# A change to a kernel

A Trainium2 kernel in raw Bass. Each change is traced through the code before it is run; then its result is given, and at the end why.

## The inputs

The reference program's inputs, by name, type and shape:

~~~text
L0_attn_x: float32 [4, 512, 128]
L0_attn_qkv_w: float32 [384, 128]
L0_attn_proj_w: float32 [128, 128]
L0_attn_proj_b: float32 [128]
L0_attn_slopes: float32 [16]
L0_ffn_w1_w: float32 [512, 128]
L0_ffn_w1_s: float32 [512]
L0_ffn_w2_w: float32 [512, 128]
L0_ffn_w2_s: float32 [512]
L0_ffn_h1_w: float32 [512, 512]
L0_ffn_h1_s: float32 [512]
L0_ffn_h2_w: float32 [512, 512]
L0_ffn_h2_s: float32 [512]
L0_ffn_w3_w: float32 [128, 512]
L0_ffn_w3_s: float32 [128]
L1_attn_ln_w: float32 [128]
L1_attn_ln_b: float32 [128]
L1_attn_proj_W: float32 [128, 128]
L1_attn_proj_b: float32 [128]
L1_attn_fconv_W: float32 [128, 128]
L1_attn_fconv_b: float32 [128]
L1_attn_bconv_W: float32 [128, 128]
L1_attn_bconv_b: float32 [128]
L1_attn_deltaBC_W: float32 [96, 128]
L1_attn_dt_W: float32 [128, 64]
L1_attn_dt_b: float32 [128]
L1_attn_A_log: float32 [128, 16]
L1_attn_D: float32 [128]
L1_ffn_w_router: float32 [8, 128]
L1_ffn_w_gate: float32 [256, 128]
L1_ffn_w_down: float32 [8, 128, 256]
L2_attn_Mq: float32 [128, 512]
L2_attn_Mk: float32 [128, 512]
L2_attn_Mv: float32 [128, 128]
L2_ffn_r1_w: float32 [64, 134]
L2_ffn_r1_b: float32 [64]
L2_ffn_r2_w: float32 [32, 64]
L2_ffn_w_up: float32 [32, 512, 128]
L2_ffn_w_down: float32 [32, 128, 256]
L2_ffn_a_up: float32 [16, 256, 128]
L2_ffn_a_down: float32 [16, 128, 128]
L3_attn_w_q: float32 [128, 128]
L3_attn_w_k: float32 [128, 128]
L3_attn_w_v: float32 [128, 128]
L3_attn_w_o: float32 [128, 128]
L3_ffn_gate_weight: float32 [8, 128]
L3_ffn_W1: float32 [8, 128, 512]
L3_ffn_b1: float32 [8, 512]
L3_ffn_W2: float32 [8, 512, 128]
L3_ffn_b2: float32 [8, 128]
L3_ffn_Ws1: float32 [128, 512]
L3_ffn_bs1: float32 [512]
L3_ffn_Ws2: float32 [512, 128]
L3_ffn_bs2: float32 [128]
~~~

## The kernel

This version passes the check below. Parts that the changes do not touch are left out, as marked.

~~~python
import concourse.bass as bass
from concourse import mybir
from contextlib import ExitStack
import numpy as np
F32 = mybir.dt.float32
BF16 = mybir.dt.bfloat16
I32 = mybir.dt.int32
U32 = mybir.dt.uint32
ALU = mybir.AluOpType
ACT = mybir.ActivationFunctionType
AX = mybir.AxisListType
B = 4
N = 512
T = B * N
C = 128
P = 128
TT = T // P
LN_EPS = 1e-5
START = 1
def cols(i, size=N):
    return bass.ds(i * size, size)
def spread(ap, size):
    return ap.unsqueeze(2).to_broadcast([ap.shape[0], ap.shape[1], size])
class Core:
# ... lines 25 to 29 left out
    def sb(self, ctx, name, shape, dt=F32):
        return ctx.enter_context(self.nc.sbuf_tensor(name, shape, dt))
    def ps(self, ctx, name, shape, dt=F32):
        return ctx.enter_context(self.nc.psum_tensor(name, shape, dt))
    def sem(self, name, software_dma=False):
        ctx = self.ctx if self.stage_ctx is None else self.stage_ctx
        handle = ctx.enter_context(self.nc.semaphore(name))
        if not software_dma:
            self.unstarted.append(handle)
        self.stage_sems.append(handle)
        return handle
# ... lines 41 to 57 left out
def layernorm_stage(core, xT, tag, out=None):
# ... lines 59 to 61 left out
    done = core.norms * B
    core.norms += 1
    with ExitStack() as mem:
# ... lines 65 to 72 left out
        def _(pe):
# ... lines 74 to 76 left out
            for i in range(B):
                pe.wait_ge(square_ready, START + done + i + 1)
# ... lines 79 to 81 left out
        def _(pool):
            for i in range(B):
                pool.wait_ge(centred_ready, START + done + i + 1)
# ... lines 85 to 87 left out
        def _(act):
            for i in range(B):
                act.wait_ge(var_ready, START + done + i + 1)
                nc.scalar.activation(logvar[:, cols(i)], var[:, cols(i)], ACT.Ln,
                                     bias=core.eps[:, 0:1]).then_inc(logvar_ready, 1)
                act.wait_ge(logvar_ready, START + done + i + 1)
# ... lines 94 to 96 left out
        def _(dve):
            for i in range(B):
                dve.wait_ge(mean_ready, START + done + i + 1)
                nc.vector.tensor_tensor(centred[:, cols(i)], xT[:, cols(i)], mean[:, cols(i)],
                                        ALU.subtract).then_inc(centred_ready, 1)
            for i in range(B):
                dve.wait_ge(rstd_ready, START + done + i + 1)
                nc.vector.tensor_tensor(out[:, cols(i)], centred[:, cols(i)], rstd[:, cols(i)], ALU.mult)
HEADS = 16
HD = C // HEADS
QT = N // P
KT = N // P
UNITS = HEADS * QT
Q_PARTS = (0, 0, 1, 1, 0, 2)
K_PARTS = (0, 1, 0, 1, 2, 0)
# ... lines 112 to 143 stand in the diff
    v_kept = core.sem(f"{tag}_v_kept")
    products = core.sem(f"{tag}_rope_products")
    rotated = core.sem(f"{tag}_rotated")
    high = core.sem(f"{tag}_high")
    rest = core.sem(f"{tag}_rest")
    middle = core.sem(f"{tag}_middle")
    low = core.sem(f"{tag}_low")
# ... lines 151 to 158 stand in the diff
        wqkv = core.sb(mem, f"{tag}_wqkv", [C, 5, C])
        rope = core.sb(mem, f"{tag}_rope", [C, 4, N])
        prod = core.sb(mem, f"{tag}_prod", [C, 2, 2, N])
        qk = core.sb(mem, f"{tag}_qk", [C, 2, 2, N])
        left = core.sb(mem, f"{tag}_left", [C, 2, 2, N])
        parts = core.sb(mem, f"{tag}_p", [C, 2, 2, 3, N], BF16)
        if alibi := bias is not None:
            window = core.sb(mem, f"{tag}_window", [P, WINDOW])
            slopes = core.sb(mem, f"{tag}_slopes", [P, HEADS])
            slope_parts = core.sb(mem, f"{tag}_slope_parts", [P, 3, HEADS])
            slope_part = core.sb(mem, f"{tag}_slope_part", [P, 3, HEADS], BF16)
            slope_rest = core.sb(mem, f"{tag}_slope_rest", [P, HEADS])
# ... lines 171 to 177 stand in the diff
        @block.sync
        def _(sp):
            sp.dma_start(wqkv[:, :, :], A[f"{tag}_wqkv"]).then_inc(w_loaded, 16)
            sp.dma_start(rope[:, :, :], A[f"{tag}_rope"]).then_inc(w_loaded, 16)
            sp.dma_start(wproj[:, :], A[f"{tag}_wproj"]).then_inc(w_loaded, 16)
            sp.dma_start(bproj[:, :], A[f"{tag}_bproj"]).then_inc(w_loaded, 16)
            if alibi:
                for dst, name in ((slopes[:, :], "slopes"), (which[:, :, :], "which"), (window[:, :], "window"),
                                  (pattern[:, :, :], "pattern"), (M["steps"][:, :], "steps")):
                    sp.dma_start(dst, A[f"{tag}_{name}"]).then_inc(slopes_loaded, 16)
            for i in range(B):
                for done, last_part in ((high, 0), (middle, 1), (low, 2)):
                    sp.wait_ge(done, START + i + 1)
                    for s in range(len(Q_PARTS)):
                        for a, part in enumerate((Q_PARTS[s], K_PARTS[s])):
# ... lines 193 to 203 stand in the diff
        def _(pe):
            pe.wait_ge(w_loaded, START + 16 * 4)
            for i in range(B):
                for n in range(4):
                    if i > 0:
                        pe.wait_ge(products, START + 4 * (i - 1) + n + 1)
                    nc.tensor.matmul(qk_ps[:, n, :], wqkv[:, n, :], xT[:, cols(i)],
                                     start=True, stop=True).then_inc(qk_ready, 1)
                if i > 0:
                    pe.wait_ge(v_kept, START + i)
                for t in range(KT):
                    at = (i * KT + t) * P
                    last = nc.tensor.matmul(v_ps[:, t, :], xT[:, at:at + P], wqkv[:, 4, :],
# ... lines 217 to 219 left out
        def _(act):
            def copy_middle(i):
                act.wait_ge(rest, START + i + 1)
                nc.scalar.activation(parts[:, i % 2, :, 1, :], left[:, i % 2, :, :], ACT.Copy).then_inc(middle, 1)
            if alibi:
                act.wait_ge(slopes_loaded, START + 16 * 5)
            for i in range(B):
                act.wait_ge(rotated, START + i + 1)
                if i > 1:
                    act.wait_ge(stored[i % 2], START + 16 * STORES * (i // 2))
                nc.scalar.activation(parts[:, i % 2, :, 0, :], qk[:, i % 2, :, :], ACT.Copy).then_inc(high, 1)
                act.wait_ge(v_ready, START + i + 1)
                nc.scalar.activation(v_all[:, i * KT:(i + 1) * KT, :], v_ps[:, :, :], ACT.Copy).then_inc(v_kept, 1)
                if i > 0:
                    copy_middle(i - 1)
                if alibi:
                    for h in range(i * PART_HEADS, (i + 1) * PART_HEADS):
                        nc.scalar.activation(bias[:, h, :], window[:, :], ACT.Copy, scale=slopes[:, h:h + 1])
            copy_middle(B - 1)
        @block.vector
        def _(dve):
            steps = [0]
            def then(instruction):
# ... lines 243 to 249 stand in the diff
                for n in range(3):
                    then(nc.vector.tensor_copy(slope_part[:, n, :], slope_rest[:, :]))
                    then(nc.vector.tensor_copy(slope_parts[:, n, :], slope_part[:, n, :]))
                    then(nc.vector.tensor_tensor(slope_rest[:, :], slope_rest[:, :], slope_parts[:, n, :],
                                                 ALU.subtract))
                for a in range(2):
                    then(nc.vector.tensor_scalar(factor[:, a, :], slope_parts[0:R, 0, :], which[:, a, 0:1],
                                                 which[:, a, 3:4], ALU.mult, ALU.add))
                    for n in (1, 2):
                        then(nc.vector.scalar_tensor_tensor(out=factor[:, a, :], in0=slope_parts[0:R, n, :],
                                                            scalar=which[:, a, n:n + 1], in1=factor[:, a, :],
                                                            op0=ALU.mult, op1=ALU.add))
            dve.wait_ge(w_loaded, START + 16 * 4)
            for i in range(B):
                if i > 0:
                    dve.wait_ge(rotated, START + i)
                for n in range(4):
                    dve.wait_ge(qk_ready, START + 4 * i + n + 1)
                    nc.vector.tensor_tensor(prod[:, n // 2, n % 2, :], qk_ps[:, n, :], rope[:, n, :],
                                            ALU.mult).then_inc(products, 1)
                dve.wait_ge(products, START + 4 * i + 4)
                if i > 1:
                    dve.wait_ge(rest, START + i - 1)
                nc.vector.tensor_tensor(qk[:, i % 2, :, :], prod[:, :, 0, :], prod[:, :, 1, :],
# ... lines 274 to 290 stand in the diff
                    pool.wait_ge(low, START + i - 1)
                nc.gpsimd.tensor_tensor(left[:, i % 2, :, :], qk[:, i % 2, :, :], parts[:, i % 2, :, 0, :],
                                        ALU.subtract).then_inc(rest, 1)
                if i > 0:
                    subtract_middle(i - 1)
                if alibi:
                    pool.wait_ge(slope_step, START + SLOPES_SPLIT)
                    for n in range(3):
                        for h in range(i * PART_HEADS, (i + 1) * PART_HEADS):
                            nc.gpsimd.tensor_scalar(M["slopes_diag"][:, n, h, :], core.ident[:, :],
                                                    slope_parts[:, n, h:h + 1], None, ALU.mult)
# ... lines 302 to 313 stand in the diff
    turn_read = core.sem(f"{tag}_turn_read")
# ... lines 315 to 325 stand in the diff
    tail_written = core.sem(f"{tag}_tail_written")
    tail_read = core.sem(f"{tag}_tail_read")
    inverse_ready = core.sem(f"{tag}_inverse")
# ... lines 329 to 336 stand in the diff
        probs = core.sb(mem, f"{tag}_probs_sb", [P, 4, 2, N])
        values = core.sb(mem, f"{tag}_values_sb", [P, GROUPS, N])
        inverse = core.sb(mem, f"{tag}_inv", [P, 2, HEADS])
        heads = core.sb(mem, f"{tag}_o", [P, QT, C])
        headsT = core.sb(mem, f"{tag}_oT", [C, N])
        biased = core.sb(mem, f"{tag}_biased", [P, 2, N]) if bias is not None else None
        spacer = core.sb(mem, f"{tag}_spacer", [1, U])
        s_ps = [core.ps(mem, f"{tag}_s_ps{n}", [P, N]) for n in range(2)]
        t_ps = [core.ps(mem, f"{tag}_t_ps{n}", [P, 2, N]) for n in range(2)]
# ... lines 346 to 348 left out
        def wait(engine, semaphore, value):
            if not isinstance(value, int) or value > 0:
                engine.wait_ge(semaphore, START + value)
        def has_scores(i):
            return not (isinstance(i, int) and i == B)
        def has_turned(i, g, lag=2):
            if isinstance(i, int):
                return 0 <= GROUPS * i + g - lag < GROUPS * B
            return True
        def before(i, g, lag):
            return (i, g - lag) if g >= lag else (i - 1, g - lag + GROUPS)
        def run(engine, body):
            body(0)
            with engine.Fori(1, B) as i:
                body(i)
# ... lines 364 to 373 stand in the diff
                    sp.wait_ge(least_split, START + k + 1)
                    for r in range(LEAST_ROWS):
                        sp.dma_start(qs[LEAST_AT + r:LEAST_AT + r + 1, g * GROUP:(g + 1) * GROUP, :]
                                     .rearrange("r h (t p) -> r (h t) p", p=P),
# ... lines 378 to 399 stand in the diff
                                      v_all[:, bass.ds(i * KT, KT), :].rearrange("p k (h d) -> p (k h) d", d=HD)) \
                    .then_inc(v_ready, 1)
        @block.tensor
        def _(pe):
            def scores(i, g, n):
                k = GROUPS * i + g
                h, t = g * GROUP + n // QT, n % QT
                if n == 0:
                    pe.wait_ge(stacks[g], START + (i + 1) * 16 * LOADS)
# ... lines 409 to 412 left out
                nc.tensor.matmul(s_ps[n % 2][:, :], qs[0:LEAST_AT, h, t * P:(t + 1) * P], ks[0:LEAST_AT, h, :],
                                 start=True, stop=True).then_inc(scores_ready, 1)
            def turn_least(i, g):
                pe.wait_ge(least_ready, START + U * (GROUPS * i + g + 1))
                nc.tensor.transpose(s_ps[1][0:U, 0:P], least[:, g % 2, :], core.ident[:, :]) \
                    .then_inc(least_turned, 1)
            def turned(i, g, n):
                k = GROUPS * i + g
# ... lines 421 to 428 stand in the diff
                last = nc.tensor.matmul(out[:, n % 2, :], ks[0:ROWS, h, t * P:(t + 1) * P], qs[0:ROWS, h, :],
                                        start=True, stop=bias is None)
                if bias is not None:
                    for r in range(3):
                        last = nc.tensor.matmul(out[:, n % 2, t * P:(t + 1) * P], M["slopes_diag"][:, r, h, :],
                                                M["steps"][:, :], start=False, stop=(r == 2))
                last.then_inc(turned_ready, 1)
            def sum_values(i, g, t, half):
                k = GROUPS * i + g
                queries = slice(half * N // 2, (half + 1) * N // 2)
# ... lines 439 to 442 left out
                for h in range(GROUP):
                    pair = 2 * t + h // 2
                    last = nc.tensor.matmul(o_ps[h * VPAD:(h + 1) * VPAD, queries], vpad[:, t, g * GROUP + h, :],
                                            probs[:, pair % 4, h % 2, queries],
                                            start=(t == 0 and half == 0), stop=(t == KT - 1 and half == 1))
                last.then_inc(values_ready, 1)
            def tail(i, use):
                wait(pe, tail_read, TAIL * i + use)
                if use < QT:
                    if use == 0:
                        pe.wait_ge(values_kept, START + GROUPS * (i + 1))
                    for g in range(GROUPS):
                        last = nc.tensor.transpose(tail_ps[:, g * P:(g + 1) * P], values[:, g, use * P:(use + 1) * P],
                                                   core.ident[:, :])
                elif use == QT:
                    for t in range(QT):
                        last = nc.tensor.transpose(tail_ps[:, t * P:(t + 1) * P], heads[:, t, :], core.ident[:, :])
                else:
                    last = nc.tensor.matmul(tail_ps[:, :], wproj[:, :], headsT[:, :], start=True, stop=True)
                last.then_inc(tail_written, 1)
            def steps(i):
                for g in range(GROUPS):
                    for n in range(U):
# ... lines 466 to 471 left out
                        if n in (1, 3) and has_turned(i, g, 3):
                            sum_values(*before(i, g, 3), KT - 1, n // 2)
# ... lines 474 to 481 left out
        def _(act):
            def exps(i, g, j):
                k = GROUPS * i + g
                wait(act, values_ready, 2 * (KT * k + j // 2 - 1))
# ... lines 486 to 488 left out
            def keep_values(i, g):
                k = GROUPS * i + g
                if g == 0:
                    wait(act, tail_written, TAIL * (i - 1) + QT)
                act.wait_ge(values_ready, START + 2 * KT * (k + 1))
                nc.scalar.activation(values[:, g, :], o_ps[:, :], ACT.Copy).then_inc(values_kept, 1)
            def steps(i):
                for g in range(GROUPS):
# ... lines 497 to 506 left out
        def _(dve):
            def least_of(i, g, n):
                k = GROUPS * i + g
                h, t = g * GROUP + n // QT, n % QT
                dve.wait_ge(scores_ready, START + U * k + n + 1)
                src = s_ps[n % 2][:, :]
                if bias is not None:
                    nc.vector.memset(spacer[:, n:n + 1], 0.0)
                    at = (QT - 1 - t) * P
                    nc.vector.tensor_tensor_reduce(
                        out=biased[:, n % 2, :], in0=src, in1=bias[:, h, at:at + N], scale=1.0, scalar=3.0e38,
# ... lines 518 to 521 left out
            def split_least(i, g, n):
                k = GROUPS * i + g
                src = s_ps[1][0:U, 0:P]
                part = [least_parts[:, g % 2, r, :] for r in range(LEAST_ROWS)]
                if n == 0:
                    dve.wait_ge(least_turned, START + k + 1)
                    nc.vector.tensor_copy(part[0], src).then_inc(split_step, 1)
                if n == 1:
                    dve.wait_ge(split_step, START + 2 * k + 1)
                    nc.vector.tensor_tensor(least_rest[:, :], src, part[0], ALU.subtract).then_inc(turn_read, 1)
                if n == 2:
                    dve.wait_ge(turn_read, START + k + 1)
                    nc.vector.tensor_copy(part[1], least_rest[:, :]).then_inc(split_step, 1)
                if n == 3:
                    dve.wait_ge(split_step, START + 2 * k + 2)
                    nc.vector.tensor_tensor(part[2], least_rest[:, :], part[1], ALU.subtract).then_inc(least_split, 1)
            def normalise(i, t):
                src = tail_ps[:, :].rearrange("p (h d) -> p h d", d=VPAD)
                dve.wait_ge(tail_written, START + TAIL * i + t + 1)
                nc.vector.reciprocal(inverse[:, t % 2, :], src[:, :, HD]).then_inc(inverse_ready, 1)
                dve.wait_ge(inverse_ready, START + QT * i + t + 1)
                nc.vector.tensor_tensor(heads[:, t, :].rearrange("p (h d) -> p h d", d=HD), src[:, :, 0:HD],
                                        spread(inverse[:, t % 2, :], HD), ALU.mult).then_inc(tail_read, 1)
            def add(i):
                dve.wait_ge(tail_written, START + TAIL * (i + 1))
                nc.vector.scalar_tensor_tensor(out=xT[:, cols(i)], in0=tail_ps[:, :], scalar=bproj[:, 0:1],
                                               in1=xT[:, cols(i)], op0=ALU.add, op1=ALU.add).then_inc(tail_read, 1)
            def steps(i):
                for g in range(GROUPS):
# ... lines 551 to 684 left out
DT_RANK = 64
BC = 2 * STATES
# ... lines 687 to 701 left out
def ssm_prepare(core, A, xn, delta, du, ud, z, bc_parts, decay, select):
# ... lines 703 to 723 left out
    with ExitStack() as mem:
# ... lines 725 to 736 left out
        middle = core.sb(mem, "s_middle_sb", [3 * BC, T], BF16)
# ... lines 738 to 741 left out
        def _(sp):
            for dst, name in ((wide[:, :, :], "wide"), (wdr[:, :], "wdr"), (wbc[:, :], "wbc"), (wdt[:, :], "wdt"),
                              (cst[:, :], "cst"), (alog[:, :], "alog"), (select[:, :, :], "select")):
                sp.dma_start(dst, A[f"s_{name}"]).then_inc(loaded, 16)
        @block.tensor
        def _(pe):
# ... lines 748 to 764 left out
            for r in range(BRANCHES):
                pe.wait_ge(left_ready, START + r + 1)
                rows = slice(r * DT_RANK, (r + 1) * DT_RANK)
                product(ps[r], wdt[rows, :], rank[rows, :], v_ps_ready)
        @block.scalar
        def _(act):
# ... lines 771 to 773 left out
            nc.scalar.activation(xp[:, :], ps[0][:, :], ACT.Identity, bias=cst[:, 2:3]).then_inc(xp_ready, 1)
            nc.scalar.activation(z[:, :], ps[0][:, :], ACT.Silu, bias=cst[:, 2:3]).then_inc(z_ready, 1)
            def softplus_terms(n):
                for r in range(BRANCHES):
                    src = ps[1 - r] if n == 0 else ps[r]
                    bias = cst[:, 3 + r:4 + r] if n == 0 else cst[:, 5:6]
# ... lines 780 to 782 left out
                    nc.scalar.activation(v[:, r, :], src[:, :], ACT.Identity, bias=bias).then_inc(v_kept, 1)
                    nc.scalar.activation(e[:, r, :], src[:, :], ACT.Abs, bias=bias).then_inc(abs_ready, 1)
# ... lines 785 to 787 left out
                nc.scalar.activation(e[:, :, :], e[:, :, :], ACT.Ln, bias=core.one[:, 0:1]).then_inc(log_ready, 1)
# ... lines 789 to 816 left out
        def _(pool):
# ... lines 818 to 821 left out
            for r in range(BRANCHES):
                pool.wait_ge(left_ready, START + r + 1)
                nc.gpsimd.tensor_copy(middle[:, :], left[:, :]).then_inc(middle_ready, 1)
                pool.wait_ge(middle_ready, START + 3 * r + 1)
                nc.gpsimd.tensor_copy(bc_parts[BC:2 * BC, r, :], middle[BC:2 * BC, :]).then_inc(middle_ready, 1)
                nc.gpsimd.tensor_tensor(bc_parts[2 * BC:3 * BC, r, :], left[2 * BC:3 * BC, :],
                                        middle[2 * BC:3 * BC, :], ALU.subtract).then_inc(middle_ready, 1)
                pool.wait_ge(middle_ready, START + 3 * r + 3)
def ssm_scan(core, xT, delta, du, ud, z, bc_parts, decay, select):
# ... lines 831 to 844 left out
    with ExitStack() as mem:
# ... lines 846 to 857 left out
        def _(pe):
            with pe.Fori(0, B) as i:
                for s in range(STEPS + RING):
# ... lines 861 to 869 left out
                    if d >= 0:
# ... lines 871 to 873 left out
                        nc.tensor.matmul(y_ps[:, :], core.ident[:, :], hc[:, d % RING, :], start=(d == 0),
# ... lines 875 to 933 left out
def moe_route(core, A, xT, combine):
# ... lines 935 to 943 left out
    with ExitStack() as mem:
# ... lines 945 to 964 left out
        def _(sp):
            for dst, name in ((wr[:, :], "m_wr"), (tri[:, :], "tri"), (ones[:, :], "ones"), (iota[:, :, :], "m_iota")):
                sp.dma_start(dst, A[name]).then_inc(loaded, 16)
# ... lines 968 to 982 left out
        def _(dve):
            done = [0]
            def then(instruction):
                instruction.then_inc(step, 1)
                done[0] += 1
                dve.wait_ge(step, START + done[0])
# ... lines 989 to 991 left out
            nc.vector.tensor_tensor(shifted[:, :, :], logits_ps[:, :, :], spread(most[:, :], E),
# ... lines 993 to 996 left out
            then(nc.vector.tensor_tensor(gates[:, :, :], gates[:, :, :], spread(total[:, :], E), ALU.mult))
# ... lines 998 to 1004 left out
            nc.vector.tensor_tensor(mask[:, :, :], iota[:, :, :], spread(indexf[:, :, 0], E), ALU.is_equal)
            then(nc.vector.tensor_tensor(second[:, :, :], iota[:, :, :], spread(indexf[:, :, 1], E), ALU.is_equal))
# ... lines 1007 to 1021 left out
            nc.vector.tensor_tensor(combine[:, :, :], gates[:, :, :], spread(total[:, :], E), ALU.mult)
def moe_experts(core, A, xT, combine):
# ... lines 1024 to 1035 left out
    with ExitStack() as mem:
# ... lines 1037 to 1050 left out
        def _(pe):
            pe.wait_ge(loaded, START + 32)
            with pe.Fori(0, B) as i:
# ... lines 1054 to 1058 left out
                for t in range(NT + 1):
# ... lines 1060 to 1070 left out
                    if t > 0:
                        pe.wait_ge(step, START + (i * NT + t) * E)
                        nc.tensor.transpose(t_ps[:, (t - 1) * P:t * P], mixed[:, (t - 1) % 2, :],
                                            core.ident[:, :]).then_inc(turned, 1)
# ... lines 1075 to 1106 left out
VPAD = 32
QUNITS = QH * KEY_TILES
def query_softmax_stage(core, A, xT):
    nc = core.nc
    loaded = core.sem("q_loaded")
    cleared = core.sem("q_cleared")
# ... lines 1113 to 1128 left out
    with ExitStack() as mem:
# ... lines 1130 to 1136 left out
        vs = core.sb(mem, "q_vs", [P, 2, KEY_TILES * QH, VPAD])
# ... lines 1138 to 1151 left out
        def _(sp):
            for dst, name in ((wqk[:, :, :], "q_wqk"), (wv[:, :], "q_wv"), (place[:, :, :], "q_place")):
                sp.dma_start(dst, A[name]).then_inc(loaded, 16)
# ... lines 1155 to 1210 left out
        def _(act):
            with act.Fori(0, B) as i:
# ... lines 1213 to 1225 left out
                for u in range(QUNITS):
# ... lines 1227 to 1230 left out
                    nc.scalar.activation(probs[:, h % 2, t, :], s_ps[u % RING][:, :], ACT.Exp,
                                         bias=most[:, u:u + 1], accum_out=sums[:, u:u + 1]).then_inc(probs_ready, 1)
# ... lines 1233 to 1238 left out
        def _(dve):
            dve.wait_ge(cleared, START + 2)
            with dve.Fori(0, B) as i:
# ... lines 1242 to 1255 left out
                for h in range(QH):
# ... lines 1257 to 1262 left out
                    us = slice(h * KEY_TILES, (h + 1) * KEY_TILES)
# ... lines 1264 to 1266 left out
                    nc.vector.tensor_tensor(
                        vs[:, h % 2, :, 0:VD].rearrange("p (t h) d -> p t h d", h=QH), v[:, :, :, :],
                        inverse[:, us].unsqueeze(2).unsqueeze(3).to_broadcast([P, KEY_TILES, QH, VD]),
# ... lines 1270 to 1279 left out
X_ST = X_SLOTS // P
ADAPTER_SCALE = 0.05
TAKEN = -2.0
def sparse_stage(core, A, xT):
    nc = core.nc
    slots_dram = nc.dram_tensor("x_slots", (X_SLOTS, C), F32).ap()
    results_dram = nc.dram_tensor("x_results", (X_SLOTS + 1, C), F32).ap()
    w_loaded = core.sem("x_w_loaded")
    dispatched = core.sem("x_dispatched", software_dma=True)
    with ExitStack() as mem:
# ... lines 1290 to 1295 left out
        with core.block() as block:
            @block.sync
            def _(sp):
                for dst, name in ((wu[:, :, :], "x_wu"), (wau[:, :, :], "x_wau"), (wd[:, :, :, :], "x_wd"),
                                  (wad[:, :, :], "x_wad")):
                    half = dst.shape[1] // 2
                    for n in range(2):
                        sp.dma_start(dst[:, n * half:(n + 1) * half], A[name][:, n * half:(n + 1) * half]) \
# ... lines 1304 to 1311 left out
def sparse_stats(core, A, xT, xt, hT):
# ... lines 1313 to 1325 left out
    with ExitStack() as mem:
# ... lines 1327 to 1341 left out
        def _(sp):
            for dst, name in ((r1x[:, :], "x_r1x"), (r1s[:, :], "x_r1s"), (r1b[:, :], "x_r1b")):
                sp.dma_start(dst, A[name]).then_inc(loaded, 16)
        @block.tensor
        def _(pe):
            for t in range(TT):
                nc.tensor.transpose(a_ps[:, t * P:(t + 1) * P], xT[:, t * P:(t + 1) * P],
                                    core.ident[:, :]).then_inc(turned, 1)
# ... lines 1350 to 1352 left out
            for t in range(TT):
                last = nc.tensor.transpose(b_ps[:, t * P:(t + 1) * P], stats[:, t, :], core.ident[:, :])
# ... lines 1355 to 1361 left out
        def _(act):
# ... lines 1363 to 1374 left out
            nc.scalar.activation(hT[:, :], a_ps[0:X_ROUTER, :], ACT.Gelu, bias=r1b[:, 0:1])
# ... lines 1376 to 1380 left out
        def _(dve):
            done = [0]
            def then(instruction):
                instruction.then_inc(step, 1)
                done[0] += 1
                dve.wait_ge(step, START + done[0])
# ... lines 1387 to 1391 left out
            then(nc.vector.tensor_tensor(centred[:, :, :], xt[:, :, :], spread(stats[:, :, 0], C), ALU.subtract))
# ... lines 1393 to 1406 left out
def sparse_route(core, A, xt, hT, weight, slot, slots_dram, results_dram, dispatched):
# ... lines 1408 to 1421 left out
    with ExitStack() as mem:
# ... lines 1423 to 1446 left out
        def _(sp):
            for dst, name in ((r2[:, :], "x_r2"), (iota[:, :, :], "x_iota"), (base[:, :], "x_base")):
                sp.dma_start(dst, A[name]).then_inc(loaded, 16)
# ... lines 1450 to 1455 left out
        def _(pe):
# ... lines 1457 to 1461 left out
            for t in range(TT):
                last = nc.tensor.transpose(turn_ps[:, t * P:(t + 1) * P], score[:, t, :], core.ident[:, :])
            last.then_inc(score_turned, 1)
            pe.wait_ge(place_ready, START + 1)
            for t in range(TT):
                last = nc.tensor.transpose(place_ps[:, t, :], placeT[:, t * P:(t + 1) * P], core.ident[0:E, 0:E])
# ... lines 1468 to 1485 left out
        def _(dve):
            done = [0]
            def then(instruction):
                instruction.then_inc(step, 1)
                done[0] += 1
                dve.wait_ge(step, START + done[0])
# ... lines 1492 to 1494 left out
            nc.vector.tensor_tensor(score[:, :, :], logits_ps[:, :, :], spread(most[:, :], E),
# ... lines 1496 to 1499 left out
            then(nc.vector.tensor_tensor(probs[:, :, :], probs[:, :, :], spread(total[:, :], E), ALU.mult))
# ... lines 1501 to 1507 left out
            for k in range(2):
                last = nc.vector.tensor_tensor(hits[:, k, :, :], iota[:, :, :], spread(indexf[:, :, k], E),
# ... lines 1510 to 1529 left out
            then(nc.vector.tensor_tensor_scan(placeT[:, :], core.ones_row[0:E, 0:1].to_broadcast([E, T]), work[:, :], 0.0,
# ... lines 1531 to 1542 left out
def sparse_experts(core, slots_dram, results_dram, wu, wd, wau, wad, w_loaded):
# ... lines 1544 to 1555 left out
    stored = core.sem("x_stored")
    UNITS_G = PAIR + 1
    with ExitStack() as mem:
        slots = core.sb(mem, "x_slots_sb", [P, X_ST, C])
# ... lines 1560 to 1575 left out
        def _(sp):
            for n in range(TURNS):
                sp.dma_start(slots[:, 4 * n:4 * n + 4, :],
# ... lines 1579 to 1581 left out
            for n in range(4):
                some = slice(n * E // 4, (n + 1) * E // 4)
                sp.wait_ge(result_ready, START + (n + 1) * E // 4)
                sp.dma_start(results_dram[n * X_SLOTS // 4:(n + 1) * X_SLOTS // 4, :]
                             .rearrange("(e s) c -> s e c", s=CAP), results[:, some, :]).then_inc(stored, 16)
            sp.wait_ge(stored, START + 64)
        @block.tensor
        def _(pe):
            for n in range(TURNS):
# ... lines 1591 to 1593 left out
                for t in range(4):
                    last = nc.tensor.transpose(t_ps[n % 2][:, t * P:(t + 1) * P], slots[:, 4 * n + t, :],
                                               core.ident[:, :])
# ... lines 1597 to 1631 left out
        def _(act):
            for n, (g, e) in enumerate(UNITS_ALL):
# ... lines 1634 to 1660 left out
def sparse_combine(core, xT, results_dram, weight, slot):
# ... lines 1662 to 1667 left out
    with ExitStack() as mem:
# ... lines 1669 to 1693 left out
        def _(pe):
            for t in range(TT):
                pe.wait_ge(mixed, START + t + 1)
                nc.tensor.transpose(y_ps[:, t * P:(t + 1) * P], y[:, t, :], core.ident[:, :]).then_inc(turned, 1)
# ... lines 1698 to 1711 left out
def choice_route(core, A, xT, gateT, w1, w2, w_loaded):
# ... lines 1713 to 1728 left out
    with ExitStack() as mem:
# ... lines 1730 to 1746 left out
        before = core.sb(mem, "c_before", [P, E])
# ... lines 1748 to 1755 left out
        def _(sp):
            for dst, name in ((wr[:, :], "c_wr"), (tri[:, :], "tri"), (ones[:, :], "ones"), (bits[:, :], "c_bits"),
                              (bitsf[:, :], "c_bitsf")):
                sp.dma_start(dst, A[name]).then_inc(loaded, 16)
# ... lines 1760 to 1762 left out
        def _(pe):
# ... lines 1764 to 1775 left out
            for t in range(TT):
                last = nc.tensor.transpose(turn_ps[:, t * P:(t + 1) * P], scores[:, t, :], core.ident[:, :])
# ... lines 1778 to 1785 left out
        def _(dve):
            done = [0]
            def then(instruction):
                instruction.then_inc(step, 1)
                done[0] += 1
                dve.wait_ge(step, START + done[0])
# ... lines 1792 to 1794 left out
            nc.vector.tensor_tensor(shifted[:, :, :], logits_ps[:, :, :], spread(most[:, :], E),
# ... lines 1796 to 1800 left out
            then(nc.vector.tensor_tensor(scores[:, :, :], scores[:, :, :], spread(total[:, :], E), ALU.mult))
# ... lines 1802 to 1834 left out
            then(nc.vector.tensor_tensor(places[:, :, :], places[:, :, :],
                                         before[:, :].unsqueeze(1).to_broadcast([P, TT, E]), ALU.add))
# ... lines 1837 to 1840 left out
def choice_experts(core, A, xT, gateT, w1, w2, w_loaded):
# ... lines 1842 to 1852 left out
    with ExitStack() as mem:
# ... lines 1854 to 1864 left out
        def _(sp):
            for dst, name in ((b1[:, :, :], "c_b1"), (b2[:, :], "c_b2"), (bs2[:, :], "c_bs2"),
                              (select[:, :, :], "c_select")):
                sp.dma_start(dst, A[name]).then_inc(loaded, 16)
# ... lines 1869 to 1905 left out
        def _(act):
            act.wait_ge(loaded, START + 64)
            with act.Fori(0, B) as i:
                for e in range(CH_ALL):
                    for m in range(CH_HT):
# ... lines 1911 to 1915 left out
                        nc.scalar.activation(hid[:, e % 2, m, :], up_ps[u % RING][:, :], ACT.Gelu_apprx_tanh,
                                             bias=b1[:, e, m:m + 1]).then_inc(gelu_ready, 1)
        @block.vector
        def _(dve):
            dve.wait_ge(loaded, START + 64)
            with dve.Fori(0, B) as i:
                for e in range(E):
# ... lines 1923 to 1925 left out
                    nc.vector.tensor_tensor(gated[:, e % 2, :, :], hid[:, e % 2, :, :],
                                            g_ps[e % 2][:, :].unsqueeze(1).to_broadcast([P, CH_HT, N]),
# ... lines 1928 to 1931 left out
def rope_tables(angles, order):
    freq, sign = order
    theta = np.arange(N, dtype=np.float32)[None, :] * angles.astype(np.float32)[:, None]
    cos, sin = np.cos(theta)[freq], np.sin(theta)[freq] * np.array(sign, np.float32)[:, None]
    scale = np.float32(-(HD ** -0.5))
    one = np.stack([cos * scale, sin * scale, cos, sin], 1).astype(np.float32)
    return np.tile(one, (HEADS, 1, 1))
def lay_attention(tag, wq, wk, wv, wproj, turn, tables):
    order = (np.arange(HEADS)[:, None] * HD + np.array(turn)[None, :]).ravel()
    w = np.stack([wq.T, wq[order].T, wk.T, wk[order].T, wv.T], 1)
    return {f"{tag}_wqkv": w, f"{tag}_rope": tables, f"{tag}_wproj": wproj.T}
def lay_attention0(I):
    L = {}
    half = HD // 2
    qkv = I["L0_attn_qkv_w"]
    angles = 1.0 / np.power(np.float32(10000.0), np.arange(0, HD, 2, dtype=np.float32) / np.float32(HD))
    L |= lay_attention("a0", qkv[:C], qkv[C:2 * C], qkv[2 * C:], I["L0_attn_proj_w"],
                       [(d + half) % HD for d in range(HD)],
                       rope_tables(angles, ([d % half for d in range(HD)], [-1] * half + [1] * half)))
# ... lines 1951 to 1964 stand in the diff
            which[r + 2, 0, part] = which[r + 2, 1, 3] = 1.0
            pattern[r + 2, 0], pattern[r + 2, 1] = past > 0, np.where(here, end - token, 0)
    L["a0_which"], L["a0_pattern"] = which, pattern
    L["a0_steps"] = np.maximum(np.arange(P)[None, :] - np.arange(P)[:, None], 0).astype(mybir.dt.np(BF16))
    L["a0_slopes"] = np.broadcast_to(I["L0_attn_slopes"][None, :], (P, HEADS))
    return L
def lay_gated_mlp(I):
    L = {}
# ... lines 1973 to 1977 left out
def lay_ssm(I):
    L = {}
    S = {k[8:]: a for k, a in I.items() if k.startswith("L1_attn_")}
# ... lines 1981 to 1986 left out
    rows = np.arange(3 * BC)[:, None, None] % BC == np.arange(BC)[None, :, None]
    L["s_select"] = np.broadcast_to(rows, (3 * BC, BC, P)).astype(mybir.dt.np(BF16))
    return L
def lay_moe(I):
    L = {}
    L["m_wr"] = I["L1_ffn_w_router"].T
    L["m_iota"] = np.broadcast_to(np.arange(EXPERTS, dtype=np.float32), (P, TT, EXPERTS))
# ... lines 1994 to 1996 left out
def lay_query_softmax(I):
# ... lines 1998 to 2000 left out
    place = np.zeros((4, VPAD, 2, 2, 4, VD), np.float32)
# ... lines 2002 to 2006 left out
def lay_sparse(I):
    L = {}
    S = {k[7:]: a for k, a in I.items() if k.startswith("L2_ffn_")}
# ... lines 2010 to 2017 left out
    L["x_iota"] = np.broadcast_to(np.arange(X_EXPERTS, dtype=np.float32), (P, TT, X_EXPERTS))
    L["x_base"] = (np.arange(X_EXPERTS, dtype=np.float32) * X_CAP).reshape(X_EXPERTS, 1)
    return L
def lay_attention3(I):
    L = {}
    half = HD // 2
    angles = np.power(np.float32(10000.0), np.float32(2.0) * np.arange(half, dtype=np.float32) / np.float32(HD))
    L |= lay_attention("a3", I["L3_attn_w_q"], I["L3_attn_w_k"], I["L3_attn_w_v"], I["L3_attn_w_o"],
                       [d ^ 1 for d in range(HD)],
                       rope_tables(angles, ([d // 2 for d in range(HD)], [-1, 1] * half)))
    L["a3_bproj"] = np.zeros((C, 1), np.float32)
    return L
def lay_choice(I):
# ... lines 2031 to 2034 left out
    L["c_bitsf"] = L["c_bits"].astype(np.float32)
# ... lines 2036 to 2042 left out
    L["c_select"] = np.broadcast_to(np.eye(CH_EXPERTS, dtype=np.float32)[:, :, None], (CH_EXPERTS, CH_EXPERTS, P))
    return L
def attention0_stage(core, A, xT):
    attention_stage(core, A, xT, "a0", alibi=True)
def attention3_stage(core, A, xT):
    attention_stage(core, A, xT, "a3", alibi=False)
# ... lines 2049 to 2051 left out
def lay_out(I):
    L = {"x": I["L0_attn_x"].reshape(T, C).T,
         "tri": (np.arange(P)[:, None] <= np.arange(P)[None, :]).astype(np.float32),
         "ones": np.ones((P, P), np.float32)}
# ... lines 2056 to 2058 left out
def network(nc, A, out):
    with ExitStack() as ctx:
        core = Core(nc, ctx)
        xT = core.sb(ctx, "xT", [C, T])
        core.ident = core.sb(ctx, "ident", [P, P])
        core.avg = core.sb(ctx, "avg", [P, P])
        core.eps = core.sb(ctx, "eps", [P, 1])
        core.one = core.sb(ctx, "one", [P, 1])
        core.ones_row = core.sb(ctx, "ones_row", [P, N])
        loaded = core.sem("x_loaded")
        zeroed = core.sem("ident_zeroed")
        with core.block() as block:
# ... lines 2071 to 2075 left out
            def _(pool):
# ... lines 2077 to 2080 left out
                nc.gpsimd.memset(core.ident[:, :], 0.0).then_inc(zeroed, 1)
                pool.wait_ge(zeroed, START + 1)
                nc.gpsimd.affine_select(out=core.ident[:, :], in_=core.ident[:, :], compare_op=ALU.not_equal,
                                        fill=1.0, base=0, pattern=[[-1, P]], channel_multiplier=1)
        for n, (stage, _) in enumerate(STAGES):
            core.run_stage(stage, A, xT)
            layernorm_stage(core, xT, f"ln{n}")
        stored = core.sem("out_stored")
        with core.block() as block:
            @block.sync
            def _(sp):
                sp.dma_start(out, xT[:, :]).then_inc(stored, 16)
                sp.wait_ge(stored, START + 16)
def kernel(**inputs):
# ... lines 2095 to 2098 left out
    for name, a in lay_out({k: np.asarray(v) for k, v in inputs.items()}).items():
        a = np.ascontiguousarray(a)
        arrays[f"in_{name}"] = a
        args[name] = nc.dram_tensor(f"in_{name}", a.shape, mybir.dt.from_np(a.dtype), kind="ExternalInput").ap()
    out = nc.dram_tensor("out_xT", (C, T), F32, kind="ExternalOutput").ap()
# ... lines 2104 to 2106 left out
~~~

## The check

Each version is built for the chip and then run in the instruction-level simulator with its race detector on. The run must end, and the outputs must be finite and agree with the reference within bounds. A version can fail by a data race, a semaphore race, a deadlock, NaN or inf, wrong values, a read of memory that it has not written, or a refusal by the build. The simulator fills memory that was never written with NaN and refuses most reads of bytes that still belong to an earlier tile.

## Change 1, to the kernel above

~~~diff
--- before.py
+++ after.py
@@ -112,32 +112,39 @@
 STACK = HD * len(Q_PARTS)
 GROUP = 4
 GROUPS = HEADS // GROUP
+VPAD = 32
 LEAST_AT = 96
 LEAST_ROWS = 3
 PAIRS_OF_TILES = QT - 1
-BIAS_ROWS = 9 * PAIRS_OF_TILES
+LOWER_ROWS = LEAST_ROWS + 9 * PAIRS_OF_TILES
 WINDOW = N + (QT - 1) * P
 def attention_stage(core, A, xT, tag, alibi):
     nc = core.nc
     stacks_dram = nc.dram_tensor(f"{tag}_stacks", (2, B, STACK, HEADS, N), BF16).ap()
-    rows = LEAST_AT + LEAST_ROWS + (BIAS_ROWS if alibi else 0)
+    rows = LEAST_AT + (LOWER_ROWS if alibi else LEAST_ROWS)
     with ExitStack() as mem:
         M = {"v": core.sb(mem, f"{tag}_v", [P, TT, C]),
              "wproj": core.sb(mem, f"{tag}_wproj", [C, C]),
              "bproj": core.sb(mem, f"{tag}_bproj", [C, 1]),
              "qs": core.sb(mem, f"{tag}_qs", [rows, HEADS, N], BF16),
-             "ks": core.sb(mem, f"{tag}_ks", [rows, HEADS, N], BF16)}
+             "ks": core.sb(mem, f"{tag}_ks", [rows, HEADS, N], BF16),
+             "vpad": core.sb(mem, f"{tag}_vpad", [P, KT, HEADS, VPAD]),
+             "stacks": [core.sem(f"{tag}_stack{g}_loaded") for g in range(GROUPS)]}
         if alibi:
             M["bias"] = core.sb(mem, f"{tag}_bias", [P, HEADS, WINDOW])
             M["steps"] = core.sb(mem, f"{tag}_steps", [P, P], BF16)
             M["slopes_diag"] = core.sb(mem, f"{tag}_slopes_diag", [P, 3, HEADS, P], BF16)
         project_and_split(core, A, xT, tag, stacks_dram, M)
         attend(core, A, xT, tag, stacks_dram, M)
+def load_stacks(sp, stacks_dram, M, g, batch):
+    mine = slice(g * GROUP, (g + 1) * GROUP)
+    for a, dst in enumerate((M["qs"], M["ks"])):
+        sp.dma_start(dst[0:STACK, mine, :], stacks_dram[a, batch, :, mine, :]).then_inc(M["stacks"][g], 16)
 def project_and_split(core, A, xT, tag, stacks_dram, M):
     nc = core.nc
-    qs, ks, v_all, wproj, bproj = M["qs"], M["ks"], M["v"], M["wproj"], M["bproj"]
-    bias = M.get("bias")
-    R, PART_HEADS = BIAS_ROWS, HEADS // B
+    qs, ks, v_all, vpad = M["qs"], M["ks"], M["v"], M["vpad"]
+    wproj, bproj, bias = M["wproj"], M["bproj"], M.get("bias")
+    R, PART_HEADS = LOWER_ROWS, HEADS // B
     w_loaded = core.sem(f"{tag}_w_loaded")
     qk_ready = core.sem(f"{tag}_qk_ready")
     v_ready = core.sem(f"{tag}_v_ready")
@@ -151,8 +158,9 @@
     stored = [core.sem(f"{tag}_parts_stored{n}") for n in range(2)]
     slopes_loaded = core.sem(f"{tag}_slopes_loaded")
     slope_step = core.sem(f"{tag}_slope_step")
-    rows_ready = core.sem(f"{tag}_bias_rows")
-    rows_placed = core.sem(f"{tag}_bias_rows_placed")
+    q_cleared = core.sem(f"{tag}_q_cleared")
+    k_cleared = core.sem(f"{tag}_k_cleared")
+    v_cleared = core.sem(f"{tag}_v_cleared")
     STORES = 2 * len(Q_PARTS)
     SLOPES_SPLIT = 1 + 3 * 3
     with ExitStack() as mem:
@@ -171,7 +179,6 @@
             factor = core.sb(mem, f"{tag}_factor", [R, 2, HEADS])
             which = core.sb(mem, f"{tag}_which", [R, 2, 4])
             pattern = core.sb(mem, f"{tag}_pattern", [R, 2, N])
-            rows = core.sb(mem, f"{tag}_rows", [R, 2, HEADS, N], BF16)
         qk_ps = core.ps(mem, f"{tag}_qk_ps", [C, 4, N])
         v_ps = core.ps(mem, f"{tag}_v_ps", [P, KT, C])
         block = mem.enter_context(core.block())
@@ -193,11 +200,12 @@
                             if part == last_part:
                                 sp.dma_start(stacks_dram[a, i, s * HD:(s + 1) * HD].rearrange("d h t -> h d t"),
                                              parts[:, i % 2, a, part, :]).then_inc(stored[i % 2], 16)
-            if alibi:
-                for a, dst in enumerate((qs, ks)):
-                    sp.wait_ge(rows_ready, START + 2 * B)
-                    sp.dma_start(dst[LEAST_AT + LEAST_ROWS:, :, :], rows[:, a, :, :]).then_inc(rows_placed, 16)
-                sp.wait_ge(rows_placed, START + 32)
+                if i == 1:
+                    sp.wait_ge(stored[0], START + 16 * STORES)
+                    sp.wait_ge(q_cleared, START + 1)
+                    sp.wait_ge(k_cleared, START + 1)
+                    for g in range(GROUPS):
+                        load_stacks(sp, stacks_dram, M, g, 0)
             for n in range(2):
                 sp.wait_ge(stored[n], START + 16 * STORES * B // 2)
         @block.tensor
@@ -243,7 +251,7 @@
                 instruction.then_inc(slope_step, 1)
                 steps[0] += 1
                 dve.wait_ge(slope_step, START + steps[0])
-            nc.vector.memset(qs[0:LEAST_AT, :, :], 0.0)
+            nc.vector.memset(qs[0:LEAST_AT, :, :], 0.0).then_inc(q_cleared, 1)
             if alibi:
                 dve.wait_ge(slopes_loaded, START + 16 * 5)
                 then(nc.vector.tensor_scalar(slope_rest[:, :], slopes[:, :], 8.0, None, ALU.mult))
@@ -274,17 +282,22 @@
                                         ALU.add).then_inc(rotated, 1)
                 if alibi:
                     mine = slice(i * PART_HEADS, (i + 1) * PART_HEADS)
-                    for a in range(2):
+                    for a, dst in enumerate((qs, ks)):
                         nc.vector.tensor_tensor(
-                            rows[:, a, mine, :], pattern[:, a, :].unsqueeze(1).to_broadcast([R, PART_HEADS, N]),
-                            spread(factor[:, a, mine], N), ALU.mult).then_inc(rows_ready, 1)
+                            dst[LEAST_AT:LEAST_AT + R, mine, :], pattern[:, a, :].unsqueeze(1).to_broadcast([R, PART_HEADS, N]),
+                            spread(factor[:, a, mine], N), ALU.mult)
         @block.gpsimd
         def _(pool):
             def subtract_middle(i):
                 pool.wait_ge(middle, START + i + 1)
                 nc.gpsimd.tensor_tensor(parts[:, i % 2, :, 2, :], left[:, i % 2, :, :], parts[:, i % 2, :, 1, :],
                                         ALU.subtract).then_inc(low, 1)
-            nc.gpsimd.memset(ks[0:LEAST_AT, :, :], 0.0)
+            if not alibi:
+                nc.gpsimd.memset(ks[LEAST_AT:LEAST_AT + LEAST_ROWS, :, :], -1.0)
+            nc.gpsimd.memset(ks[0:LEAST_AT, :, :], 0.0).then_inc(k_cleared, 1)
+            nc.gpsimd.memset(vpad[:, :, :, :], 0.0).then_inc(v_cleared, 1)
+            pool.wait_ge(v_cleared, START + 1)
+            nc.gpsimd.memset(vpad[:, :, :, HD:HD + 1], 1.0)
             for i in range(B):
                 pool.wait_ge(high, START + i + 1)
                 if i > 1:
@@ -302,12 +315,11 @@
             subtract_middle(B - 1)
 def attend(core, A, xT, tag, stacks_dram, M):
     nc = core.nc
-    qs, ks, v_all, wproj, bproj = M["qs"], M["ks"], M["v"], M["wproj"], M["bproj"]
+    qs, ks, v_all, vpad, wproj, bproj = M["qs"], M["ks"], M["v"], M["vpad"], M["wproj"], M["bproj"]
     bias = M.get("bias")
     ROWS = qs.shape[0]
     U = GROUP * QT
-    VPAD = 32
-    stacks = [core.sem(f"{tag}_stack{g}_loaded") for g in range(GROUPS)]
+    stacks = M["stacks"]
     scores_ready = core.sem(f"{tag}_scores")
     least_ready = core.sem(f"{tag}_least")
     least_turned = core.sem(f"{tag}_least_turned")
@@ -315,11 +327,8 @@
     split_step = core.sem(f"{tag}_split_step")
     least_split = core.sem(f"{tag}_least_split")
     least_placed = [core.sem(f"{tag}_least_placed{n}") for n in range(2)]
-    minus_ready = core.sem(f"{tag}_minus_ready")
-    minus_placed = core.sem(f"{tag}_minus_placed")
     turned_ready = core.sem(f"{tag}_turned_scores")
     probs_ready = core.sem(f"{tag}_probs")
-    v_cleared = core.sem(f"{tag}_v_cleared")
     v_ready = core.sem(f"{tag}_v_padded")
     values_ready = core.sem(f"{tag}_values")
     values_kept = core.sem(f"{tag}_values_kept")
@@ -329,8 +338,6 @@
     LOADS = 2
     TAIL = QT + 2
     with ExitStack() as mem:
-        vpad = core.sb(mem, f"{tag}_vpad", [P, KT, HEADS, VPAD])
-        minus = core.sb(mem, f"{tag}_minus", [LEAST_ROWS, HEADS, N], BF16)
         least = core.sb(mem, f"{tag}_least_sb", [P, 2, U])
         least_parts = core.sb(mem, f"{tag}_least_parts", [U, 2, LEAST_ROWS, P], BF16)
         least_rest = core.sb(mem, f"{tag}_least_rest", [U, P])
@@ -364,10 +371,6 @@
             body(B)
         @block.sync
         def _(sp):
-            def load(g, batch):
-                mine = slice(g * GROUP, (g + 1) * GROUP)
-                for a, dst in enumerate((qs, ks)):
-                    sp.dma_start(dst[0:STACK, mine, :], stacks_dram[a, batch, :, mine, :]).then_inc(stacks[g], 16)
             def steps(i, first=False, last=False):
                 for g in range(GROUPS):
                     k = GROUPS * i + g
@@ -378,22 +381,13 @@
                                      least_parts[:, g % 2, r, :]).then_inc(least_placed[g % 2], 16)
                     if not (first if g < 2 else last):
                         sp.wait_ge(turned_ready, START + U * (k - 1))
-                        load((g + 2) % GROUPS, i if g < 2 else i + 1)
-            for g in range(GROUPS):
-                load(g, 0)
-            sp.wait_ge(minus_ready, START + 1)
-            sp.dma_start(ks[LEAST_AT:LEAST_AT + LEAST_ROWS, :, :], minus[:, :, :]).then_inc(minus_placed, 16)
+                        load_stacks(sp, stacks_dram, M, (g + 2) % GROUPS, i if g < 2 else i + 1)
             steps(0, first=True)
             with sp.Fori(1, B - 1) as i:
                 steps(i)
             steps(B - 1, last=True)
         @block.gpsimd
         def _(pool):
-            nc.gpsimd.memset(minus[:, :, :], -1.0).then_inc(minus_ready, 1)
-            nc.gpsimd.memset(vpad[:, :, :, :], 0.0).then_inc(v_cleared, 1)
-            pool.wait_ge(v_cleared, START + 1)
-            nc.gpsimd.memset(vpad[:, :, :, HD:HD + 1], 1.0).then_inc(v_cleared, 1)
-            pool.wait_ge(v_cleared, START + 2)
             with pool.Fori(0, B) as i:
                 pool.wait_ge(values_ready, START + 2 * KT * GROUPS * i)
                 nc.gpsimd.tensor_copy(vpad[:, :, :, 0:HD].rearrange("p k h d -> p (k h) d"),
@@ -421,8 +415,6 @@
                 h, t = g * GROUP + n % GROUP, n // GROUP
                 if n == 0:
                     pe.wait_ge(least_placed[g % 2], START + 16 * LEAST_ROWS * (2 * i + g // 2 + 1))
-                    if isinstance(i, int) and i == 0 and g == 0:
-                        pe.wait_ge(minus_placed, START + 16)
                 if n % 2 == 0:
                     wait(pe, probs_ready, U // 2 * k + n // 2 - 1)
                 out = t_ps[n // 2 % 2]
@@ -1951,14 +1943,15 @@
     L["a0_bproj"] = I["L0_attn_proj_b"].reshape(C, 1)
     L["a0_window"] = np.maximum(8.0 * (np.arange(P)[:, None] + (QT - 1) * P - np.arange(WINDOW)[None, :]),
                                 0.0).astype(np.float32)
-    which, pattern = np.zeros((BIAS_ROWS, 2, 4), np.float32), np.zeros((BIAS_ROWS, 2, N), np.float32)
+    which, pattern = np.zeros((LOWER_ROWS, 2, 4), np.float32), np.zeros((LOWER_ROWS, 2, N), np.float32)
+    which[:LEAST_ROWS, :, 3], pattern[:LEAST_ROWS, 1] = 1.0, -1.0
     token = np.arange(N)
     for j in range(PAIRS_OF_TILES):
         end = (j + 1) * P - 1
         past = np.where(token > end, token - end, 0)
         here = (token > end - P) & (token <= end)
         for part in range(3):
-            r = 9 * j + 3 * part
+            r = LEAST_ROWS + 9 * j + 3 * part
             for n, distance in enumerate((past - past % 2, past % 2)):
                 which[r + n, 0, 3] = which[r + n, 1, part] = 1.0
                 pattern[r + n, 0], pattern[r + n, 1] = distance, here
~~~

### Trace

1. Hunks in order.
- Hunk 1: `VPAD`, `LOWER_ROWS` = 3 + 27 = 30 (replaces `BIAS_ROWS`); `rows` = 126 or 99; `vpad` and the `stacks` semaphores move to `attention_stage`; new `load_stacks`.
- Hunk 2: `rows_ready`, `rows_placed` go; `q_cleared`, `k_cleared`, `v_cleared` come.
- Hunk 3: SBUF `rows` goes.
- - Hunk 4: the `rows` DMAs go; at `i == 1` SP loads batch 0 into `qs`, `ks` rows 0:48.
- Hunk 5: the `qs` memset increments `q_cleared`.
- Hunk 6: DVE writes partitions 96:126 of `qs`, `ks`; Pool memsets `ks[96:99]`, `ks[0:96]`, `vpad`.
- Hunks 7 to 9: `attend` takes `vpad`, `stacks` from `M`; `minus`, its semaphores and `v_cleared` go.
- Hunk 10: local `load` goes.
- Hunk 11: the first loads, the `minus` DMA and the Pool memsets leave `attend`.
- Hunk 12: the `minus_placed` wait goes.
- Hunk 13: `which`, `pattern` gain three leading rows.

2. Shapes and space. Old `rows` with bias: 96 + 3 + 27 = 126; new: 96 + 30 = 126. Without bias 99 both times. `vpad` is 4 × 16 × 32 × 4 B = 8 KiB per partition and now lives through `project_and_split`. With bias that block drops `rows`, 2 × 16 × 512 × 2 B = 32 KiB. Without bias it lacks `bias` (16 × 896 × 4 B = 56 KiB), so it stays below the passing bias stage. `attend` loses `minus`. The peak of the bias stage does not grow, and the stage without bias stays below it.

3. Can the wait on `stored[0]` be met by different increments? `STORES` = 12. Trip 0 issues 12 stores on `stored[0]`, trip 1 issues 12 on `stored[1]`. Then `sp.wait_ge(stored[0], START + 16 * STORES)` waits for 1 + 192 = 193. Trip 2's stores on `stored[0]` are issued by SP only after this wait. So 193 is the full count of trip 0's stores, and the Trainium skill, DMA: Bandwidth & Descriptors, states that the full increment means the data has landed. `stacks_dram[a, 0]` is complete before `load_stacks(..., 0)` reads it. ACT's waits, 193 at i = 2 on `stored[0]` and 193 at i = 3 on `stored[1]`, are untouched.

4. Deadlock at the new waits? Trip 0's stores need only `high`, `middle`, `low` at 2, already passed. `q_cleared` comes from DVE's first instruction, `k_cleared` from Pool's first or second, with no wait in front. The Pool wait on `v_cleared` (2) follows its own increment. No cycle forms.

5. Loads against the memsets of rows 0:96. `STACK` = 8 × 6 = 48, so the loads write rows 0:48 inside the zeroed range. `sp.wait_ge(q_cleared, START + 1)` and `sp.wait_ge(k_cleared, START + 1)` stand before them, and each semaphore gets one increment attached to its memset. The write-after-write is ordered. Other writers of `qs`, `ks` in this block touch partitions 96 upward only.

6. The `stacks` semaphores across blocks. `core.sem` enters them in `self.stage_ctx`, so they outlive both blocks, and appends them to `self.unstarted`. They are created before the first block, which presumably sets them to `START`; `core.block` (lines 41 to 57) is left out. Counts: batch 0 gives each `stacks[g]` 32, so 33. `pe.wait_ge(stacks[g], START + (i + 1) * 16 * LOADS)` wants 33 at i = 0, 65 at i = 1, 129 at i = 3. Reloads: i = 0, g = 2 waits `turned_ready` at 1 + 16 × 1 and loads group 0 of batch 1; i = 1, g = 0 loads group 2 of batch 1; i = 3 loads groups 2, 3 only. Each group gets four loads, as before. Does the first block end with loads unwaited? SP's last waits cover `stored` only. The loads' destinations are `qs`, `ks` rows 0:48, which stay allocated; their first readers, the `scores` matmuls, wait on 33. The freed buffers of the first block are not touched by them. Batch 1's reload follows `turned_ready`, which follows that PE wait.

7. Operands of the new DVE write. Output `dst[96:126, mine, :]`, bf16 SBUF, starts at partition 96 and stays within quadrant 3. Inputs `pattern` and `factor` both start at partition 0. The Trainium skill, VectorE: DVE Perf Modes, says the back end compares the start partitions of the SBUF inputs and refuses when they differ, and ties the hang to two inputs in different quadrants; here both agree. Its model of held instructions treats the output's start quadrant as a separate quantity that only holds an instruction. Thirty channels from quadrant 0 to quadrant 3 is thus the expected legal form; how the builder checks it is not printed. `slope_parts[0:R]` with R = 30 fits 128 partitions, and `which`, `factor` have 30 rows.

8. Is `factor` ordered before this read? Every `factor` instruction goes through `then`, which waits on `slope_step`. `pattern` arrives under `slopes_loaded` at 81, waited by DVE. The four trips write heads 0:4, 4:8, 8:12, 12:16, disjoint. The increment `rows_ready` is gone, and with it the only waiter, removed in hunk 4. Readers are the `turned` matmuls in `attend`, behind the block boundary, the same boundary that orders `bias` and `slopes_diag`, written without increments; its code is left out. The `least_parts` DMAs overwrite `qs[96:99]` only in `attend`, after `least_split`.

9. Values of rows 96:99 with bias. `which[0:3, a]` = (0, 0, 0, 1), so `factor` = `slope_parts` × 0 + 1, plus two zero terms, = 1. `pattern[0:3, 1]` = −1 gives `ks[96:99]` = −1, the old `minus` value. `pattern[0:3, 0]` = 0 gives `qs[96:99]` = 0, later replaced by the least rows. Bias rows: r = 3 + 9j + 3·part; j = 0, part 0 gives r = 3, partition 99; j = 2, part 2 gives r = 27, and r + 2 = 29, partition 125. The old layout put old row 0 at 99 and old row 26 at 125. The placement matches.

10. Without bias. `nc.gpsimd.memset(ks[96:99], -1.0)` starts at partition 96 on SBUF, covers all 16 heads, and is disjoint from the next memset on 0:96. `turned` reads `ks[0:99]`; the block boundary takes over from `minus_placed`. `qs[96:99]` is written by the least DMAs per group before `least_placed` (49 at i = 0, g = 0 and 1), unchanged.

11. `vpad`. The zero memset increments `v_cleared`, Pool waits for 2, then column 8 gets 1.0: ordered. The last memset has no increment; the following Pool instructions write `left`, `parts`, `slopes_diag`, not `vpad`. In `attend` the copy writes columns 0:8 and `sum_values` reads all 32 after the boundary. The second wait on `v_cleared` goes: the memset that it followed is no longer in the same block. `v_cleared` and `minus_*` have no remaining printed use in `attend`. A later `VPAD = 32` at module level repeats the same value.

12. Weighing. No step found a certain fault. The riskiest new access is the early load into `qs`, `ks` rows 0:48 that stays in flight across the block end; it is closed in front by the waits on `stored[0]`, `q_cleared`, `k_cleared`, and behind by `pe.wait_ge(stacks[g], START + (i + 1) * 16 * LOADS)`. Residual risks lie in unprinted code: the handling of semaphores at the block boundary, and a builder check on the output at partition 96. The forecast is a pass.

Verdict before the run: it passes the check (chance of passing: 80 in 100).

### Result

The version failed with a data race.

~~~text
RaceCondition: Serialization hazard (Pool instruction with Q7 core 0 writing SBUF partitions 96-111 then Pool instruction with Q7 core 6 writing SBUF partitions 96-111): the earlier instruction is Pool instruction #308 and engine Pool is only synchronized with Pool instructions through #307 when the current instruction issues; two Q7 cores both reading, or both writing, the same 16 SBUF partitions at the same time can corrupt data and hang the Pool engine (seen on trn2 hardware). Make the Pool engine wait for the earlier instruction's completion before it issues the current one.
Earlier instruction:
I-8993 :  PL Memset out=[dt.bfloat16@a3_ks_set+786432:[[8192, 3], [1, 8192]]] mode=Const constant=49024 
Current instruction:
I-8995 :  PL Memset out=[dt.float32@a3_vpad_set:[[2048, 128], [1, 2048]]] mode=Const constant=0  update:S[a3_v_cleared]++1
~~~

## Trying a fix

The message sets Pool instruction #308, the memset of `a3_ks` (three partitions; 786432 = 96 × 8192, so partition 96), against the later memset of `a3_vpad`. Q7 cores are counted from the operand's start partition: the first has core 0 on 96-111, the second, from partition 0 over 128, has core 6 there. Pool is synchronized only through #307. The memset of `ks[0:LEAST_AT]` between them gives no wait, and `pool.wait_ge(v_cleared, START + 1)` comes after the `vpad` memset. Change 1's line `nc.gpsimd.memset(ks[LEAST_AT:LEAST_AT + LEAST_ROWS, :, :], -1.0)` set it off; step 10 compared only bytes. A repair must separate the two cores. DVE already writes these rows with bias, so it can fill them here, with no new count.

~~~diff
--- before.py
+++ after.py
@@ -253,4 +253,6 @@
                 dve.wait_ge(slope_step, START + steps[0])
             nc.vector.memset(qs[0:LEAST_AT, :, :], 0.0).then_inc(q_cleared, 1)
+            if not alibi:
+                nc.vector.memset(ks[LEAST_AT:LEAST_AT + LEAST_ROWS, :, :], -1.0)
             if alibi:
                 dve.wait_ge(slopes_loaded, START + 16 * 5)
@@ -293,6 +295,4 @@
                 nc.gpsimd.tensor_tensor(parts[:, i % 2, :, 2, :], left[:, i % 2, :, :], parts[:, i % 2, :, 1, :],
                                         ALU.subtract).then_inc(low, 1)
-            if not alibi:
-                nc.gpsimd.memset(ks[LEAST_AT:LEAST_AT + LEAST_ROWS, :, :], -1.0)
             nc.gpsimd.memset(ks[0:LEAST_AT, :, :], 0.0).then_inc(k_cleared, 1)
             nc.gpsimd.memset(vpad[:, :, :, :], 0.0).then_inc(v_cleared, 1)
~~~

Pool's remaining instructions in this block start at partition 0, so each core keeps its own 16 partitions. DVE's rows 96:99 are disjoint from Pool's memset and from the loads of rows 0:48, and no semaphore count or space total changes. The first reader stands behind the block boundary, which likely orders this unsignalled DVE write as it does the one with bias. A later fault in `a3`, hidden so far, is the main risk; a pass is expected. Chance of passing: 90 in 100.

The patched version passed the check.

The pass shows that the check finds no other fault of the `a3` block behind this one; the patched version was not run on a chip. It cures the fault and adds no wait. The memset of `ks[96:99]` now stands in DVE's queue, behind that of `qs`. That the block boundary orders the unsignalled DVE write rests on left-out code.

## Why change 1 failed

The case turns on a rule from the message: two Q7 cores must not both read, or both write, the same 16 partitions at once, even in different tensors. The Trainium skill, GPSIMD Engine Reference, agrees that consecutive Pool instructions are no barrier between cores. Before the change the memset next to that of `vpad` wrote `minus` from partition 0, and a DMA carried the −1 rows to partition 96. On trn2 the overlap has been seen to corrupt data and hang the engine; whether the two cores meet depends on timing.

The trace in hindsight. Step 10 stopped short at "is disjoint from the next memset on 0:96": the words hold, but it took disjoint bytes for safety and compared only the next instruction. The `vpad` memset, one instruction further, covers partitions 96 to 98 as well.

Step 11 checked what follows the `vpad` memsets and not what precedes the first. The Pool block shows the gap: three memsets in a row, the first with no `then_inc`. The question of which core serves a write that starts at partition 96 was not asked.

Step 12 then named the early load as the riskiest access. Its sentence that the residual risks lie in unprinted code is false: the memsets that collide are printed in the diff. The recounts in steps 3 and 6 that support that load hold, and the patched version keeps it.

To carry over. When a change adds or moves a GpSimd compute instruction, count the Q7 cores from the start partition of each operand. Compare partitions and cores, not only bytes, with every Pool instruction before or after it that no Pool wait on the earlier one's completion, explicit drain or block boundary separates from it. Two writes, or two reads, of the same 16 partitions by different cores count even in different tensors; the same core on both sides is not this hazard.
